# A change to a kernel

A Trainium2 kernel in raw Bass. Each change is traced through the code before it is run; then its result is given, and at the end why.

## The inputs

From the reference program:

~~~python
kernel_name = 'mk_flamingo_gated_d1_seqx_r2_3cc987'
~~~

The reference program's inputs, by name, type and shape:

~~~text
x: float32 [8, 512, 1024]
ctx_2048: float32 [8, 512, 1024]
g_xattn: float32 [1]
g_ffn: float32 [1]
L0_xattn_time_decay: float32 [1024]
L0_xattn_time_first: float32 [1024]
L0_ffn_w1: float32 [4096, 1024]
L0_ffn_b1: float32 [4096]
L0_ffn_w2: float32 [1024, 4096]
L0_ffn_b2: float32 [1024]
~~~

## The kernel

This version passes the check below. Parts that the changes do not touch are left out, as marked.

~~~python
import concourse.bass as bass
from concourse import mybir
from contextlib import ExitStack
F32 = mybir.dt.float32
BF16 = mybir.dt.bfloat16
ALU = mybir.AluOpType
ACT = mybir.ActivationFunctionType
AX = mybir.AxisListType.X
RMAX = bass.bass_isa.ReduceOp.max
class Chain:
    def __init__(self, eng, sem):
        self.eng, self.sem, self.base, self.n = eng, sem, 0, 0
# ... lines 13 to 29 left out
    def sync(self):
        self.eng.wait_ge(self.sem, self.base + self.n)
def ge(eng, sem, value):
    if not isinstance(value, int) or value > 0:
        eng.wait_ge(sem, value)
def flamingo_wkv_ffn(nc, x, ctx, g_xattn, g_ffn, time_decay, time_first, w1, b1, w2, b2, out):
    NB, T, D = x.shape
    I = w1.shape[0]
    P = 128
    NT = T // P
    NC = D // P
    NI = I // P
    HALF = D // 2
    CH = NC // 2
    NTB = NB
    G0 = 4
# ... lines 46 to 50 left out
    QMAX, QEPS, LNEPS = 127.0, 1e-8, 1e-5
# ... lines 52 to 56 left out
    def batch_view(t, b):
        return t[bass.ds(b, 1)].rearrange("o (t p) c -> p (o t) c", p=P)
    with ExitStack() as es:
        def sb(name, shape, dt):
            return es.enter_context(nc.sbuf_tensor(name, shape, dt))
        def sem(name):
            return es.enter_context(nc.semaphore(name))
# ... lines 64 to 66 left out
        def words(at, n):
            return arena[:, at:at + n]
        def x_at(b):
            return arena[:, bass.ds(A_W + b * XS, XS)].rearrange("p (t c) -> p t c", t=NT)
        V = [words(i * 2048, 2048).rearrange("p (t c) -> p t c", t=NT) for i in range(4)]
        EK = [words(8192 + i * 2048, 2048).rearrange("p (t c) -> p t c", t=NT) for i in range(2)]
        S_W = T + 2
        STATE = words(12288, 2 * S_W).rearrange("p (a s) -> p a s", a=2)
        ND = [words(13320 + i * 1024, 1024).rearrange("p (a s) -> p a s", a=2) for i in range(2)]
# ... lines 76 to 84 stand in the diff
        W1B = [words(X[4] + 2048 + i * 512, 512).bitcast(BF16) for i in range(2)]
        W1S = [words(a, 512).bitcast(BF16).rearrange("p (c i) -> p c i", c=NC)
               for a in (X[4] + 3072, X[4] + 3584, X[6], X[6] + 512)]
        W2F = words(X[5], I)
        HF = [words(X[4] + i * 2048, 2048) for i in range(4)]
        W2B = [words(X[6] + 1024 + i * 512, 512).bitcast(BF16) for i in range(2)]
        SROW = words(X[6] + 2048, D)
        BROW = words(X[6] + 3072, D)
# ... lines 93 to 97 left out
        w1T0 = sb("w1T0", [P, G0, NC, P], BF16)
        qb = sb("qb", [P, 2, D], BF16)
        identf = sb("identf", [P, P], F32)
        identb = sb("identb", [P, P], BF16)
        hmax = sb("hmax", [P, G0 * NTB + (NI - G0) * NG], F32)
# ... lines 103 to 110 stand in the diff
        cols = sb("cols", [P, 2 * NC + NI], F32)
        td, tf_, b1c = cols[:, 0:NC], cols[:, NC:2 * NC], cols[:, 2 * NC:2 * NC + NI]
        am1, sw1, iw1, sc1 = (sb(n, [P, 2 * G0], F32) for n in ("am1", "sw1", "iw1", "sc1"))
        am2, sw2 = (sb(n, [P, NC], F32) for n in ("am2", "sw2"))
        dec, eu, lsc, lbi = (sb(n, [P, NC], F32) for n in ("dec", "eu", "lsc", "lbi"))
        one = sb("one", [P, 24], F32)
        g2, tg = one[:, 0:2], one[:, 2:4]
        eps_c, magic_c = one[:, 4:5], one[:, 5:6]
        amr, ams, y0, y1, y2c, isx, sx = (one[:, i:i + 1] for i in range(6, 13))
        hmr, hms, sh, ish, tsh, iw2 = (one[:, i:i + 1] for i in range(13, 19))
        psum = es.enter_context(nc.psum_tensor("psum", [P, 8, 512], F32))
        def bank(k):
            return psum[:, k, :]
# ... lines 124 to 137 stand in the diff
        x2_st, x2_st7 = sem("x2_st"), sem("x2_st7")
        v2_ready, r2_ready, am_ready, amr_ready, ylog_ready, q_coef = (
            sem(n) for n in ("v2_ready", "r2_ready", "am_ready", "amr_ready", "ylog_ready", "q_coef"))
        xn_ready, qb_ready, xq_T, xq_ready = (sem(n) for n in ("xn_ready", "qb_ready", "xq_T", "xq_ready"))
        mm1, gelu, h_max = sem("mm1"), sem("gelu"), sem("h_max")
        h_st = [sem(f"h_st{i}") for i in range(4)]
        w1_ld = [sem(f"w1_ld{i}") for i in range(2)]
        w1_inv, w1_b, w1_T = sem("w1_inv"), sem("w1_b"), sem("w1_T")
        w2_ld = sem("w2_ld")
        w2_inv, w2_b, w2_T, w2_ready = (sem(n) for n in ("w2_inv", "w2_b", "w2_T", "w2_ready"))
        sw2_st, srow_ld, brow_ld = sem("sw2_st"), sem("srow_ld"), sem("brow_ld")
        hm_ready, hmr_ready, h_coef, srow_ok, brow_ok = (
            sem(n) for n in ("hm_ready", "hmr_ready", "h_coef", "srow_ok", "brow_ok"))
        hf_ld = [sem(f"hf_ld{i}") for i in range(4)]
        hn_ready, hq_ready, mm2 = (sem(n) for n in ("hn_ready", "hq_ready", "mm2"))
        x2b_ld = [sem(f"x2b_ld{i}") for i in range(2)]
        x2b_ok, o_ready = sem("x2b_ok"), sem("o_ready")
        o_st = [sem(f"o_st{i}") for i in range(2)]
        dve_own, act_own = sem("dve_own"), sem("act_own")
        act_stat, pool_own = sem("act_stat"), sem("pool_own")
# ... lines 158 to 163 stand in the diff
            def _(sp):
                def load_x(b, par):
                    sp.dma_start(x_at(b), batch_view(x, b)).then_inc(x_ld[par], 16)
                    load_v(b, par)
                def load_v(b, par):
# ... lines 169 to 186 stand in the diff
                    sp.dma_start(batch_view(x2_dram, b), x_at(b)).then_inc(done, 16)
                def next_load(b, par):
                    sp.wait_ge(kv_T, NC * (b + 1))
                    load_x(b + 2, par)
                next_load(0, 0)
                with sp.Fori(0, 2) as it:
                    for k in range(2):
                        b = 2 * it + 1 + k
                        store_x2(b - 1, x2_st)
                        next_load(b, (1 + k) % 2)
# ... lines 197 to 202 stand in the diff
                    sp.wait_ge(gelu, G0 * (tb + 1))
                    for i in range(G0):
                        sp.dma_start(h_dram[bass.ds(2 * tb, 2), :, i, :].rearrange("t p s -> p t s"),
                                     h_ramp(tb)[:, i, :].rearrange("p (t s) -> p t s", t=2)
                                     ).then_inc(h_st[k], 16)
                for tb in range(NTB - 1):
                    store_ramp(tb, tb % 4)
                    if tb == 4:
                        for m in (4, 5):
                            sp.dma_start(W1F[m % 2], w1[m * P:(m + 1) * P, :]).then_inc(w1_ld[m % 2], 16)
# ... lines 213 to 296 left out
            def _(pool):
# ... lines 298 to 305 left out
                def round_weights(dst, src, inv, done):
                    own(nc.gpsimd.tensor_scalar(src, src, inv, MAGIC, ALU.mult, ALU.add))
                    pool.sem_inc(pool_steps, 1)
                    nc.gpsimd.tensor_scalar(dst, src, 1.0, -MAGIC, ALU.mult, ALU.add).then_inc(done, 1)
                def ekv(b, gen, par, hf, tiles):
                    pool.wait_ge(v_ld[2 * par + hf], 16 * gen)
                    for t in tiles:
                        pool.wait_ge(ek_ready, NC * b + NT * hf + t + 1)
                        v = V[2 * par + hf][:, t, :]
                        nc.gpsimd.tensor_tensor(v, v, EK[hf][:, t, :], ALU.mult).then_inc(ekv_ready, 1)
                def divide(n, s):
                    pool.wait_ge(recip, n + 1)
                    nd = ND[s % 2]
                    nc.gpsimd.tensor_tensor(nd[:, 0, :], nd[:, 0, :], nd[:, 1, :], ALU.mult).then_inc(y_ready, 1)
                def batch(b, gen, gen_next, par, last):
                    for s in range(NC):
                        if s < 2:
                            ekv(b, gen, par, 1, (2 * s, 2 * s + 1))
# ... lines 324 to 333 stand in the diff
                    batch(2 * it + 2, it + 2, it + 2, 0, False)
                batch(LAST, NB // 2, None, 1, True)
                pool.wait_ge(am_ready, 1)
                nc.gpsimd.partition_all_reduce(ams, amr, P, RMAX).then_inc(amr_ready, 1)
                def round_w1(m, slot, k):
                    pool.wait_ge(w1_inv, m + 1)
                    ge(pool, w1_T, m - 1)
                    pool.sem_inc(pool_steps, 1)
                    round_weights(W1B[slot], W1F[slot], iw1[:, G0 + k:G0 + k + 1], w1_b)
                def round_w2(u, r, slot, k):
                    pool.wait_ge(w2_inv, r + 1)
                    ge(pool, w2_T, u - 1)
                    pool.sem_inc(pool_steps, 1)
# ... lines 347 to 378 left out
            def _(act):
                own = Chain(act, act_own)
                stat = Lagged(act, act_stat)
                def apart():
                    act.sem_inc(act_steps, 1)
                def x_sums(b, gen, par, tiles):
                    act.wait_ge(x_ld[par], 16 * gen)
                    for t in tiles:
                        k = stat.slot()
                        apart()
                        stat.count(nc.scalar.activation(qb[:, k, :], x_at(b)[:, t, :], ACT.Identity, scale=-1.0 / D,
                                                        accum_out=nm[:, NT * par + t:NT * par + t + 1]))
                def x_squares(b, par, tiles):
                    for t in tiles:
                        c = NT * par + t
                        k = stat.slot()
                        apart()
                        stat.count(nc.scalar.activation(qb[:, k, :], x_at(b)[:, t, :], ACT.Square, bias=nm[:, c:c + 1],
# ... lines 397 to 403 stand in the diff
                def exp_k(b, par, hf, tiles):
                    act.wait_ge(x_coef, b + 1)
                    ge(act, kv_T, NC * (b - 1) + CH * (hf + 1))
                    apart()
                    for t in tiles:
                        c = NT * par + t
                        nc.scalar.activation(EK[hf][:, t, :], x_at(b)[:, t, hf * HALF:(hf + 1) * HALF], ACT.Exp,
                                             scale=rstd[:, c:c + 1], bias=kb[:, c:c + 1]).then_inc(ek_ready, 1)
                def x2_sums(b, tiles):
                    act.wait_ge(x2_ready, NC * (b + 1))
                    for t in tiles:
                        k = stat.slot()
                        apart()
                        stat.count(nc.scalar.activation(qb[:, k, :], x_at(b)[:, t, :], ACT.Identity, scale=-1.0 / D,
                                                        accum_out=nm2[:, bass.ds(NT * b + t, 1)]))
                def x2_square(b, t):
                    stat.sync()
                    if t:
                        act.wait_ge(x2_max, NT * b + t)
                    apart()
                    nc.scalar.activation(SQ, x_at(b)[:, t, :].rearrange("p (a s) -> p a s", a=2), ACT.Square,
                                         bias=nm2[:, bass.ds(NT * b + t, 1)],
                                         accum_out=ss2[:, bass.ds(NT * b + t, 1)]).then_inc(x2_sq, 1)
                def reciprocal(n, s):
                    den = ND[s % 2][:, 1, :]
                    act.wait_ge(nd_ready, n + 1)
                    own(nc.scalar.activation(den, den, ACT.Ln, scale=lsc[:, s:s + 1]))
                    nc.scalar.activation(den, den, ACT.Exp, scale=-1.0, bias=lbi[:, s:s + 1]).then_inc(recip, 1)
                def batch(b, gen_next, par, first, last):
                    for s in range(NC):
                        reciprocal(NC * b + s, s)
                        if s < 2:
                            exp_k(b, par, 1, (2 * s, 2 * s + 1))
                        if s == 0 and not last:
                            x_sums(b + 1, gen_next, 1 - par, ACT_TILES)
                        if s == 1 and not last:
                            x_squares(b + 1, 1 - par, ACT_TILES)
                        if s == 2 and not first:
                            x2_sums(b - 1, (0, 1, 2))
                        if s == 2 and not last:
                            x_rsqrt(b + 1, 1 - par)
                        if s == 3 and not first:
                            x2_sums(b - 1, (3,))
                        if s == 4 and not last:
# ... lines 448 to 458 stand in the diff
                own(nc.scalar.activation(dec[:, :], td[:, :], ACT.Exp))
                nc.scalar.activation(dec[:, :], dec[:, :], ACT.Exp, scale=-1.0).then_inc(const_ok, 1)
                nc.scalar.activation(eu[:, :], tf_[:, :], ACT.Exp).then_inc(const_ok, 1)
                own(nc.scalar.activation(lsc[:, :], lbi[:, :], ACT.Exp))
                exp_k(0, 0, 0, range(NT))
                batch(0, 1, 0, True, False)
# ... lines 465 to 478 stand in the diff
                act.wait_ge(amr_ready, 2)
                own(nc.scalar.activation(y0, ams, ACT.Ln))
# ... lines 481 to 485 left out
                def ramp_gelu(tb, i):
                    act.wait_ge(mm1, G0 * tb + i + 1)
                    apart()
                    nc.scalar.activation(h_ramp(tb)[:, i, :], bank(i), ACT.Gelu, scale=sc1[:, i:i + 1],
                                         bias=b1c[:, i:i + 1]).then_inc(gelu, 1)
                act.wait_ge(x2_st, 16 * 7)
                act.wait_ge(x2_st7, 16)
# ... lines 493 to 498 stand in the diff
                        normalise(NT * tb + i + AHEAD)
                for tb in (NTB - 2, NTB - 1):
# ... lines 501 to 504 left out
                def group_gelu(q, jj, tg):
# ... lines 506 to 508 left out
                    act.wait_ge(h_st[tg], 2 * 16 * G0 + 16 * (j - G0))
# ... lines 510 to 526 left out
            def _(dve):
# ... lines 528 to 542 left out
                def residual(b, n, s):
                    dve.wait_ge(y_T, n + 1)
                    xs = x_at(b)[:, :, s * P:(s + 1) * P]
                    nc.vector.scalar_tensor_tensor(out=xs, in0=bank(4 + s % 2).rearrange("p (t c) -> p t c", t=NT),
                                                   scalar=tg[:, 0:1], in1=xs, op0=ALU.mult, op1=ALU.add
                                                   ).then_inc(x2_ready, 1)
# ... lines 549 to 553 left out
                def x_coefs(b, par):
                    c = slice(NT * par, NT * par + NT)
                    dve.wait_ge(x_r0, b + 1)
                    own(nc.vector.tensor_scalar(rt[:, c], ss[:, c], 1.0 / D, LNEPS, ALU.mult, ALU.add))
# ... lines 558 to 580 stand in the diff
                                            ).then_inc(x2_max, 1)
                def batch(b, gen_next, par, first, last):
                    for s in range(NC):
                        n = NC * b + s
                        scan(n, s)
                        if s >= 2:
                            residual(b, n - 2, s - 2)
# ... lines 588 to 651 stand in the diff
                    tb_x = arena[:, bass.ds(A_W + k * D, D)]
# ... lines 653 to 664 stand in the diff
                    round_x(k + 2, 2)
# ... lines 666 to 682 stand in the diff
                round_x(3, 3)
# ... lines 684 to 701 stand in the diff
                    nc.vector.tensor_copy(W1S[slot], bank_t(6 + slot % 2)).then_inc(w1_ready, 1)
                def prep_w2(r):
                    dve.wait_ge(w2_ld, 16 * (r + 1))
                    c = bass.ds(r, 1)
                    own(nc.vector.tensor_reduce(am2[:, c], W2F, axis=AX, op=ALU.max, apply_absolute_value=True))
                    w_scales_last = w_scales(am2[:, c], sw2[:, c], iw2)
                    w_scales_last.then_inc(w2_inv, 1)
                W2_LINKS = 2
# ... lines 710 to 725 stand in the diff
                    nc.vector.tensor_reduce(hmax[:, bass.ds(RAMP_GELU + g, 1)], HST[tg_], axis=AX, op=ALU.max,
                                            apply_absolute_value=True).then_inc(h_max, 1)
                def turn_dve(q, jj, last):
# ... lines 729 to 746 left out
                with dve.Fori(1, NQ - 1) as q:
                    own.enter(G0 * W1_LINKS + W2_LINKS, q - 1)
# ... lines 749 to 754 stand in the diff
                nc.vector.tensor_reduce(hmr, hmax[:, :], axis=AX, op=ALU.max).then_inc(hm_ready, 1)
                dve.wait_ge(hmr_ready, 1)
# ... lines 757 to 764 stand in the diff
                        dve.wait_ge(mm2, 2 * (B - 1))
                    nc.vector.tensor_scalar(HQ[par][:, 8 * k:8 * k + 8, :],
                                            HF[k].rearrange("p (i s) -> p i s", i=8), -MAGIC, None, ALU.add
                                            ).then_inc(hq_ready, 1)
                def finish(B, tt):
                    dve.wait_ge(mm2, 2 * B + tt + 1)
                    own(nc.vector.tensor_tensor(T2B[tt].rearrange("p (a s) -> p a s", a=2),
                                                psum[:, 2 * tt:2 * tt + 2, :],
                                                SROW.rearrange("p (a s) -> p a s", a=2), ALU.mult))
                    dve.wait_ge(x2b_ok, 2 * B + tt + 1)
# ... lines 775 to 780 stand in the diff
                finish(0, 0)
                finish(0, 1)
                with dve.Fori(0, (NB2 - 2) // 2) as it:
                    own.enter(4, it)
# ... lines 785 to 794 left out
            def _(pe):
                def transposes(dst, src, n, ident):
                    for i in range(n):
# ... lines 798 to 813 stand in the diff
                                          lambda t: src[:, t, cc * P:(cc + 1) * P], NT, identf[:, :])
                    last.then_inc(kv_T, 1)
# ... lines 816 to 820 left out
                def batch(b, par, first, last):
                    for s in range(NC):
                        if s < NC - 1:
                            kv_transpose(b, par, s + 1)
                        elif not last:
# ... lines 826 to 843 stand in the diff
                    pe.wait_ge(w1_ready, G0 + m - 1)
                    transposes(lambda c: bank_t(6 + slot)[:, c, :], lambda c: W1B[slot][:, c * P:(c + 1) * P], NC,
                               identb[:, :]).then_inc(w1_T, 1)
                def ramp_product(tb, i):
                    ge(pe, gelu, G0 * (tb - 1) + i + 1)
                    for c in range(NC):
                        last = nc.tensor.matmul(bank(i), w1T0[:, i, c, :], xqT(tb)[:, c, :],
                                                start=(c == 0), stop=(c == NC - 1))
                    last.then_inc(mm1, 1)
                def ramp(tb, more):
                    pe.wait_ge(xq_ready, NT * (tb + 1))
# ... lines 855 to 869 stand in the diff
                ramp(NTB - 1, False)
                def w2_transpose(u, slot):
                    pe.wait_ge(w2_b, u + 1)
                    ge(pe, w2_ready, u - 1)
                    transposes(lambda c: bank_t(4 + slot)[:, c, :], lambda c: W2B[slot][:, c * P:(c + 1) * P], NC,
                               identb[:, :]).then_inc(w2_T, 1)
                def group_product(q, jj, tg_):
                    j = G0 * q + jj
                    g = NG * (j - G0) + tg_
                    if tg_ == 0:
                        pe.wait_ge(w1_ready, j + 1)
                    pe.wait_ge(gelu, RAMP_GELU + g - 1)
                    for c in range(NC):
                        for h in range(2):
                            last = nc.tensor.matmul(bank(2 * (tg_ % 2) + h), W1S[jj][:, c, :],
# ... lines 885 to 903 left out
                def block_product(B, par):
                    for tt in range(2):
                        ge(pe, o_ready, 2 * (B - 1) + tt + 1)
                        for i in range(NI):
                            if tt == 0 and i % 8 == 0:
                                pe.wait_ge(hq_ready, 4 * B + i // 8 + 1)
                            for h in range(2):
                                last = nc.tensor.matmul(bank(2 * tt + h), HQ[par][:, i, tt * P:(tt + 1) * P],
# ... lines 912 to 938 left out
~~~

## The check

Each version is built for the chip and then run in the instruction-level simulator with its race detector on. The run must end, and the outputs must be finite and agree with the reference within bounds. A version can fail by a data race, a semaphore race, a deadlock, NaN or inf, wrong values, a read of memory that it has not written, or a refusal by the build. The simulator fills memory that was never written with NaN and refuses most reads of bytes that still belong to an earlier tile. The race detector takes semaphore waits and drains, with what follows from them, as order. Queue order serves between TensorE's matmuls and transposes, except in the row-tile case below; on another engine it does not order a compute instruction's write after an earlier compute instruction's read, whatever the distance. It also counts as data races, when nothing orders them, two engines on one PSUM bank and 32-partition quadrant, reads included; two matmuls from different row tiles of one tiling mode into one bank and quadrant; and two Pool instructions in which different Q7 cores both read or both write the same 16 partitions, the cores being counted from each operand's start partition. A wait on an engine's compute instruction covers its earlier compute instructions. Most reads of SBUF or PSUM bytes last written under another tensor's name are refused, padding included.

## Change 1, to the kernel above

~~~diff
--- before.py
+++ after.py
@@ -76,9 +76,9 @@
         def xqT(tb):
             return arena[:, bass.ds(tb * 2048, 2048)].bitcast(BF16).rearrange("p (c s) -> p c s", c=NC)
         HQ = [words(i * 4096, 4096).bitcast(BF16).rearrange("p (i s) -> p i s", i=NI) for i in range(2)]
+        W1F0 = [words(i * D, D) for i in range(G0)]
+        W1B0 = [words(8192 + i * 512, 512).bitcast(BF16) for i in range(G0)]
         X = [A_W + b * XS for b in range(NB)]
-        W1F0 = [words(X[7] + i * D, D) for i in range(G0)]
-        W1B0 = [words(X[6] + i * 512, 512).bitcast(BF16) for i in range(G0)]
         ROWS = words(X[6] + 2048, P)
         W2T = words(X[0], 4 * XS).bitcast(BF16).rearrange("p (i h) -> p i h", i=NI)
         W1F = [words(X[4] + i * D, D) for i in range(2)]
@@ -103,8 +103,8 @@
         nm, ss, lv, rstd, rt, kb = (sb(n, [P, 2 * NT], F32) for n in
                                         ("nm", "ss", "lv", "rstd", "rt", "kb"))
         DVE_TILES, ACT_TILES = range(NT // 2), range(NT // 2, NT)
-        bns = sb("bns", [P, len(DVE_TILES), 12], F32)
-        bnm = sb("bnm", [P, len(DVE_TILES), 2], F32)
+        bns = sb("bns", [P, NT, 12], F32)
+        bnm = sb("bnm", [P, NT, 2], F32)
         NTT = NB * NT
         nm2, ss2, mx2, rs2, tq2, qs, qo = (sb(n, [P, NTT], F32) for n in
                                            ("nm2", "ss2", "mx2", "rs2", "tq2", "qs", "qo"))
@@ -124,14 +124,18 @@
         def bank_t(k):
             return psum[:, k, :].bitcast(BF16).rearrange("p (c i) -> p c i", c=NC)
         SQ = psum[:, 6:8, :]
+        SQ_LAST = (SQ, psum[:, 4:6, :])
         ident_f, ident_ok = sem("ident_f"), sem("ident_ok")
         const_ld, rows_zero, rows_T, w1a_ld = sem("const_ld"), sem("rows_zero"), sem("rows_T"), sem("w1a_ld")
+        g_ld = sem("g_ld")
+        x0_ld = [sem(f"x0_ld{t}") for t in range(NT)]
         x_ld = [sem(f"x_ld{i}") for i in range(2)]
         v_ld = [sem(f"v_ld{i}") for i in range(4)]
-        memset_ok, const_dve, const_ok = sem("memset_ok"), sem("const_dve"), sem("const_ok")
+        tanh_ok, memset_ok, const_dve, const_ok = sem("tanh_ok"), sem("memset_ok"), sem("const_dve"), sem("const_ok")
         w1a_inv, w1a_b, w1a_t, w1_ready = sem("w1a_inv"), sem("w1a_b"), sem("w1a_t"), sem("w1_ready")
         bn_ready, x_r0, x_coef = sem("bn_ready"), sem("x_r0"), sem("x_coef")
-        ek_ready, ekv_ready = sem("ek_ready"), sem("ekv_ready")
+        ek_ready, ekv_ready, ekv_dve = sem("ek_ready"), sem("ekv_ready"), sem("ekv_dve")
+        bn2_ready = sem("bn2_ready")
         kv_T, scans, nd_ready, recip, y_ready, y_T, x2_ready = (
             sem(n) for n in ("kv_T", "scans", "nd_ready", "recip", "y_ready", "y_T", "x2_ready"))
         x2_sq, x2_max = sem("x2_sq"), sem("x2_max")
@@ -158,6 +162,7 @@
         act_steps, pool_steps, dve_steps = sem("act_steps"), sem("pool_steps"), sem("dve_steps")
         RAMP_GELU = G0 * NTB
         LAST = NB - 1
+        EKV_DVE = (2, 3)
         AHEAD = NT + 2
         with nc.Block() as block:
             @block.sync
@@ -169,18 +174,19 @@
                     for hf in range(2):
                         sp.dma_start(V[2 * par + hf], batch_view(ctx, b)[:, :, hf * HALF:(hf + 1) * HALF]
                                      ).then_inc(v_ld[2 * par + hf], 16)
-                sp.dma_start(x_at(0), batch_view(x, 0)).then_inc(x_ld[0], 16)
-                for i in range(G0):
-                    sp.dma_start(W1F0[i], w1[i * P:(i + 1) * P, :]).then_inc(w1a_ld, 16)
-                load_v(0, 0)
+                def load_x0(t):
+                    sp.dma_start(x_at(0)[:, t, :], x[0, t * P:(t + 1) * P, :]).then_inc(x0_ld[t], 16)
+                load_x0(0)
+                for i, g in enumerate((g_xattn, g_ffn)):
+                    sp.dma_start(g2[:, i:i + 1], g.rearrange("(a n) -> a n", a=1).to_broadcast([P, 1])
+                                 ).then_inc(g_ld, 16)
+                for t in range(1, NT):
+                    load_x0(t)
                 sp.wait_ge(rows_zero, 1)
                 sp.dma_start(ROWS[0:NC, :], time_decay.rearrange("(c p) -> c p", p=P)).then_inc(const_ld, 16)
                 sp.dma_start(ROWS[NC:2 * NC, :], time_first.rearrange("(c p) -> c p", p=P)).then_inc(const_ld, 16)
                 sp.dma_start(ROWS[2 * NC:2 * NC + NI, :], b1.rearrange("(i p) -> i p", p=P)).then_inc(const_ld, 16)
-                sp.dma_start(g2[:, 0:1], g_xattn.rearrange("(a n) -> a n", a=1).to_broadcast([P, 1])
-                             ).then_inc(const_ld, 16)
-                sp.dma_start(g2[:, 1:2], g_ffn.rearrange("(a n) -> a n", a=1).to_broadcast([P, 1])
-                             ).then_inc(const_ld, 16)
+                load_v(0, 0)
                 load_x(1, 1)
                 def store_x2(b, done):
                     sp.wait_ge(x2_ready, NC * (b + 1))
@@ -197,6 +203,9 @@
                 store_x2(4, x2_st)
                 next_load(5, 1)
                 store_x2(5, x2_st)
+                sp.wait_ge(kv_T, NC * LAST)
+                for i in range(G0):
+                    sp.dma_start(W1F0[i], w1[i * P:(i + 1) * P, :]).then_inc(w1a_ld, 16)
                 store_x2(6, x2_st)
                 store_x2(7, x2_st7)
                 def store_ramp(tb, k):
@@ -324,10 +333,12 @@
                         if s in (5, 6) and not last:
                             ekv(b + 1, gen_next, 1 - par, 0, (2 * s - 10, 2 * s - 9))
                         divide(NC * b + s, s)
-                for i in range(G0):
-                    pool.wait_ge(w1a_inv, i + 1)
-                    round_weights(W1B0[i], W1F0[i], iw1[:, i:i + 1], w1a_b)
-                ekv(0, 1, 0, 0, range(NT))
+                        if last and s >= CH:
+                            i = s - CH
+                            pool.wait_ge(w1a_inv, i + 1)
+                            pool.wait_ge(kv_T, NC * LAST + CH)
+                            round_weights(W1B0[i], W1F0[i], iw1[:, i:i + 1], w1a_b)
+                ekv(0, 1, 0, 0, (0, 1))
                 batch(0, 1, 1, 0, False)
                 with pool.Fori(0, (NB - 2) // 2) as it:
                     batch(2 * it + 1, it + 1, it + 2, 1, False)
@@ -397,7 +408,8 @@
                                                         accum_out=ss[:, c:c + 1]))
                 def x_rsqrt(b, par):
                     c = slice(NT * par, NT * par + NT)
-                    stat.sync()
+                    if not isinstance(b, int) or b > 0:
+                        stat.sync()
                     act.wait_ge(bn_ready, b + 1)
                     own(nc.scalar.activation(lv[:, c], ss[:, c], ACT.Ln, scale=1.0 / D, bias=eps_c))
                     nc.scalar.activation(rstd[:, c], lv[:, c], ACT.Exp, scale=-0.5).then_inc(x_r0, 1)
@@ -448,11 +460,9 @@
                             exp_k(b + 1, 1 - par, 0, range(NT))
                         if s in (3, 4, 5, 6) and not first:
                             x2_square(b - 1, s - 3)
-                act.wait_ge(const_ld, 80)
-                own(nc.scalar.activation(tg, g2, ACT.Tanh))
+                act.wait_ge(g_ld, 32)
+                nc.scalar.activation(tg, g2, ACT.Tanh).then_inc(tanh_ok, 1)
                 nc.scalar.preload_act_table_set("natural_log_exp_and_others")
-                x_sums(0, 1, 0, ACT_TILES)
-                x_squares(0, 0, ACT_TILES)
                 act.wait_ge(memset_ok, 1)
                 x_rsqrt(0, 0)
                 act.wait_ge(const_dve, 1)
@@ -465,14 +475,22 @@
                 with act.Fori(0, (NB - 2) // 2) as it:
                     own.enter(2 * (NC + 1), it)
                     stat.enter(2 * (2 * len(ACT_TILES) + NT), it)
-                    batch(2 * it + 1, it + 2, 1, False, False)
+                    batch(2 * it + 1, it + 1, 1, False, False)
                     batch(2 * it + 2, it + 2, 0, False, False)
                 own.leave((NB - 2) // 2)
                 stat.leave((NB - 2) // 2)
                 batch(LAST, None, 1, False, True)
-                x2_sums(LAST, range(NT))
+                x2_sums(LAST, (0,))
+                stat.sync()
                 for t in range(NT):
-                    x2_square(LAST, t)
+                    c = NT * LAST + t
+                    if t == 1:
+                        act.wait_ge(bn2_ready, 1)
+                    if t >= 2:
+                        act.wait_ge(x2_max, c - 1)
+                    nc.scalar.activation(SQ_LAST[t % 2], x_at(LAST)[:, t, :].rearrange("p (a s) -> p a s", a=2),
+                                         ACT.Square, bias=nm2[:, c:c + 1], accum_out=ss2[:, c:c + 1]
+                                         ).then_inc(x2_sq, 1)
                 act.wait_ge(v2_ready, 1)
                 own(nc.scalar.activation(rs2[:, :], tq2[:, :], ACT.Ln))
                 nc.scalar.activation(rs2[:, :], rs2[:, :], ACT.Exp, scale=-0.5).then_inc(r2_ready, 1)
@@ -493,6 +511,7 @@
                 act.wait_ge(q_coef, 1)
                 for k in range(AHEAD):
                     normalise(k)
+                act.wait_ge(q_coef, 2)
                 with act.Fori(0, NTB - 2) as tb:
                     for i in range(G0):
                         ramp_gelu(tb, i)
@@ -558,23 +577,50 @@
                     newton(rstd[:, c], rt[:, c], lv[:, c])
                     own(nc.vector.tensor_tensor(kb[:, c], nm[:, c], rstd[:, c], ALU.mult))
                     nc.vector.tensor_scalar(kb[:, c], kb[:, c], -SHIFT, None, ALU.add).then_inc(x_coef, 1)
-                def x_bn(b, gen, par):
-                    dve.wait_ge(x_ld[par], 16 * gen)
-                    for i, t in enumerate(DVE_TILES):
-                        for a in range(2):
-                            last_bn = nc.vector.bn_stats(bns[:, i, 6 * a:6 * a + 6],
-                                                         x_at(b)[:, t, a * HALF:(a + 1) * HALF])
-                            if a:
-                                own(last_bn)
+                def bn_half(b, t, a):
+                    return nc.vector.bn_stats(bns[:, t, 6 * a:6 * a + 6], x_at(b)[:, t, a * HALF:(a + 1) * HALF])
+                def bn_join(tiles):
                     dve.sem_inc(dve_steps, 1)
-                    for i, t in enumerate(DVE_TILES):
-                        last_bn = nc.vector.bn_aggr(bnm[:, i, :], bns[:, i, :])
-                        if i:
-                            own(last_bn)
-                    c = slice(NT * par, NT * par + len(DVE_TILES))
-                    own(nc.vector.tensor_scalar(nm[:, c], bnm[:, :, 0], -1.0, None, ALU.mult))
-                    nc.vector.tensor_scalar(ss[:, c], bnm[:, :, 1], float(D), None, ALU.mult).then_inc(bn_ready, 1)
-                X_LINKS = 6 + 4
+                    for t in tiles:
+                        last_bn = nc.vector.bn_aggr(bnm[:, t, :], bns[:, t, :])
+                    own(last_bn)
+                def x_bn(b, gen, par, tiles):
+                    if gen is not None:
+                        dve.wait_ge(x_ld[par], 16 * gen)
+                    for t in tiles:
+                        if gen is None:
+                            dve.wait_ge(x0_ld[t], 16)
+                        bn_half(b, t, 0)
+                        last_bn = bn_half(b, t, 1)
+                    own(last_bn)
+                    bn_join(tiles)
+                    c = slice(NT * par, NT * par + len(tiles))
+                    own(nc.vector.tensor_scalar(nm[:, c], bnm[:, 0:len(tiles), 0], -1.0, None, ALU.mult))
+                    nc.vector.tensor_scalar(ss[:, c], bnm[:, 0:len(tiles), 1], float(D), None, ALU.mult
+                                            ).then_inc(bn_ready, 1)
+                X_LINKS = 6 + 3
+                X2_BN = range(1, NT)
+                def x2_bn(a):
+                    dve.wait_ge(x2_ready, NC * LAST + CH * (a + 1))
+                    for t in X2_BN:
+                        last_bn = bn_half(LAST, t, a)
+                    if a:
+                        own(last_bn)
+                        bn_join(X2_BN)
+                        nc.vector.tensor_scalar(nm2[:, NT * LAST + 1:NTT], bnm[:, 1:NT, 0], -1.0, None, ALU.mult
+                                                ).then_inc(bn2_ready, 1)
+                def w_scales(am, sw, inv):
+                    own(nc.vector.tensor_scalar(sw, am, 1.0 / QMAX, QEPS, ALU.mult, ALU.max))
+                    dve.sem_inc(dve_steps, 1)
+                    return nc.vector.reciprocal(inv, sw)
+                def prep_w1a(i):
+                    dve.wait_ge(w1a_ld, 16 * G0)
+                    own(nc.vector.tensor_reduce(am1[:, i:i + 1], W1F0[i], axis=AX, op=ALU.max,
+                                                apply_absolute_value=True))
+                    w_scales(am1[:, i:i + 1], sw1[:, i:i + 1], iw1[:, i:i + 1]).then_inc(w1a_inv, 1)
+                def evict_w1a(i):
+                    dve.wait_ge(w1a_t, i + 1)
+                    nc.vector.tensor_copy(w1T0[:, i], bank_t(i)).then_inc(w1_ready, 1)
                 def x2_largest(b, t):
                     dve.wait_ge(x2_sq, NT * b + t + 1)
                     nc.vector.tensor_reduce(mx2[:, bass.ds(NT * b + t, 1)], SQ, axis=mybir.AxisListType.XY, op=ALU.max
@@ -588,64 +634,67 @@
                         elif not first:
                             residual(b - 1, n - 2, s + NC - 2)
                         if s == 0 and not last:
-                            x_bn(b + 1, gen_next, 1 - par)
+                            x_bn(b + 1, gen_next, 1 - par, DVE_TILES)
                         if s == 3 and not last:
                             x_coefs(b + 1, 1 - par)
+                        if last and 1 <= s <= G0:
+                            prep_w1a(s - 1)
                         if s >= 4 and not first:
                             x2_largest(b - 1, s - 4)
+                        if last and s == CH + 2:
+                            x2_bn(0)
                 own(nc.vector.memset(eps_c, LNEPS))
                 own(nc.vector.memset(STATE[:, :, :], 0.0))
                 nc.vector.memset(magic_c, MAGIC).then_inc(memset_ok, 1)
-                def w_scales(am, sw, inv):
-                    own(nc.vector.tensor_scalar(sw, am, 1.0 / QMAX, QEPS, ALU.mult, ALU.max))
-                    dve.sem_inc(dve_steps, 1)
-                    return nc.vector.reciprocal(inv, sw)
-                x_bn(0, 1, 0)
-                dve.wait_ge(w1a_ld, 16 * G0)
-                for i in range(G0):
-                    own(nc.vector.tensor_reduce(am1[:, i:i + 1], W1F0[i], axis=AX, op=ALU.max,
-                                                apply_absolute_value=True))
-                    w_scales(am1[:, i:i + 1], sw1[:, i:i + 1], iw1[:, i:i + 1]).then_inc(w1a_inv, 1)
-                    if i == 1:
-                        x_coefs(0, 0)
+                x_bn(0, None, 0, range(NT))
                 dve.wait_ge(rows_T, 1)
                 own(nc.vector.tensor_copy(cols[:, :], bank(3)[:, 0:2 * NC + NI]))
                 own(nc.vector.tensor_scalar(lbi[:, :], tf_[:, :], 0.0, -1.0, ALU.max, ALU.mult))
                 own(nc.vector.tensor_scalar(lbi[:, :], lbi[:, :], -UCAP, SHIFT, ALU.max, ALU.add))
                 nc.vector.tensor_scalar(tf_[:, :], tf_[:, :], UCAP, None, ALU.min).then_inc(const_dve, 1)
-                for i in range(G0):
-                    dve.wait_ge(w1a_t, i + 1)
-                    nc.vector.tensor_copy(w1T0[:, i], bank_t(4 + i)).then_inc(w1_ready, 1)
+                x_coefs(0, 0)
+                dve.wait_ge(v_ld[0], 16)
+                for t in EKV_DVE:
+                    dve.wait_ge(ek_ready, t + 1)
+                    nc.vector.tensor_tensor(V[0][:, t, :], V[0][:, t, :], EK[0][:, t, :], ALU.mult
+                                            ).then_inc(ekv_dve, 1)
                 dve.wait_ge(const_ok, 2)
+                dve.wait_ge(tanh_ok, 1)
                 batch(0, 1, 0, True, False)
                 with dve.Fori(0, (NB - 2) // 2) as it:
                     own.enter(2 * X_LINKS, it)
-                    batch(2 * it + 1, it + 2, 1, False, False)
+                    batch(2 * it + 1, it + 1, 1, False, False)
                     batch(2 * it + 2, it + 2, 0, False, False)
                 own.leave((NB - 2) // 2)
                 batch(LAST, None, 1, False, True)
                 N = NC * NB
                 residual(LAST, N - 2, NC - 2)
                 residual(LAST, N - 1, NC - 1)
+                x2_bn(1)
                 for t in range(NT):
-                    x2_largest(LAST, t)
+                    dve.wait_ge(x2_sq, NT * LAST + t + 1)
+                    nc.vector.tensor_reduce(mx2[:, NT * LAST + t:NT * LAST + t + 1], SQ_LAST[t % 2],
+                                            axis=mybir.AxisListType.XY, op=ALU.max).then_inc(x2_max, 1)
                 nc.vector.tensor_scalar(tq2[:, :], ss2[:, :], 1.0 / D, LNEPS, ALU.mult, ALU.add).then_inc(v2_ready, 1)
+                dve.wait_ge(v2_ready, 1)
+                dve.wait_ge(x2_max, NTT)
+                own(nc.vector.reciprocal(qo[:, :], tq2[:, :]))
+                own(nc.vector.tensor_tensor(qo[:, :], qo[:, :], mx2[:, :], ALU.mult))
+                nc.vector.tensor_reduce(amr, qo[:, :], axis=AX, op=ALU.max).then_inc(am_ready, 1)
+                evict_w1a(0)
+                dve.wait_ge(amr_ready, 1)
+                nc.vector.tensor_scalar(ams, ams, (QMAX * QEPS) ** 2, None, ALU.max).then_inc(amr_ready, 1)
                 dve.wait_ge(r2_ready, 1)
                 newton(rs2[:, :], tq2[:, :], qs[:, :])
-                own(nc.vector.tensor_tensor(qo[:, :], rs2[:, :], rs2[:, :], ALU.mult))
-                dve.wait_ge(x2_max, NTT)
-                own(nc.vector.tensor_tensor(qo[:, :], qo[:, :], mx2[:, :], ALU.mult))
-                nc.vector.tensor_reduce(amr, qo[:, :], axis=AX, op=ALU.max).then_inc(am_ready, 1)
-                dve.wait_ge(amr_ready, 1)
-                nc.vector.tensor_scalar(ams, ams, (QMAX * QEPS) ** 2, None, ALU.max).then_inc(amr_ready, 1)
                 dve.wait_ge(ylog_ready, 1)
                 newton(y0, ams, y1)
                 own(nc.vector.tensor_scalar(isx, y0, QMAX, None, ALU.mult))
+                own(nc.vector.tensor_scalar(qs[:, :], rs2[:, :], isx, None, ALU.mult))
+                nc.vector.tensor_tensor(qo[:, :], nm2[:, :], qs[:, :], ALU.mult).then_inc(q_coef, 1)
                 own(nc.vector.tensor_tensor(y2c, y0, ams, ALU.mult))
                 own(nc.vector.tensor_scalar(sx, y2c, 1.0 / QMAX, None, ALU.mult))
-                own(nc.vector.tensor_scalar(qs[:, :], rs2[:, :], isx, None, ALU.mult))
-                own(nc.vector.tensor_scalar(sc1[:, 0:G0], sw1[:, 0:G0], sx, None, ALU.mult))
-                nc.vector.tensor_tensor(qo[:, :], nm2[:, :], qs[:, :], ALU.mult).then_inc(q_coef, 1)
+                nc.vector.tensor_scalar(sc1[:, 0:G0], sw1[:, 0:G0], sx, None, ALU.mult).then_inc(q_coef, 1)
+                evict_w1a(1)
                 def round_x(k, t):
                     dve.wait_ge(xn_ready, k + 1)
                     ge(dve, xq_T, k - 1)
@@ -653,12 +702,19 @@
                     nc.vector.tensor_scalar(qb[:, t % 2, :], tb_x, MAGIC, -MAGIC, ALU.add, ALU.add).then_inc(qb_ready, 1)
                 def evict_x(tb, t):
                     dve.wait_ge(xq_T, NT * tb + t + 1)
-                    nc.vector.tensor_copy(xqT(tb)[:, :, t * P:(t + 1) * P], bank_t(4 + t % 2)).then_inc(xq_ready, 1)
+                    nc.vector.tensor_copy(xqT(tb)[:, :, t * P:(t + 1) * P], bank_t(4 + t)).then_inc(xq_ready, 1)
                 def ramp_max(tb, i):
                     c = G0 * tb + i
                     dve.wait_ge(gelu, c + 1)
                     nc.vector.tensor_reduce(hmax[:, bass.ds(c, 1)], h_ramp(tb)[:, i, :], axis=AX, op=ALU.max,
                                             apply_absolute_value=True).then_inc(h_max, 1)
+                def prep_w1(m, slot, k, gen):
+                    col = G0 + k
+                    dve.wait_ge(w1_ld[slot], 16 * gen)
+                    own(nc.vector.tensor_reduce(am1[:, col:col + 1], W1F[slot], axis=AX, op=ALU.max,
+                                                apply_absolute_value=True))
+                    own(w_scales(am1[:, col:col + 1], sw1[:, col:col + 1], iw1[:, col:col + 1]))
+                    nc.vector.tensor_scalar(sc1[:, col:col + 1], sw1[:, col:col + 1], sx, None, ALU.mult).then_inc(w1_inv, 1)
                 def ramp(tb, more):
                     k = NT * (tb + 1)
                     evict_x(tb + 1, 0)
@@ -666,17 +722,21 @@
                     evict_x(tb + 1, 1)
                     round_x(k + 3, 3)
                     ramp_max(tb, 0)
-                    ramp_max(tb, 1)
                     evict_x(tb + 1, 2)
                     if more:
                         round_x(k + 4, 0)
+                    ramp_max(tb, 1)
                     evict_x(tb + 1, 3)
                     if more:
                         round_x(k + 5, 1)
+                    else:
+                        prep_w1(0, 0, 0, 1)
+                        prep_w1(1, 1, 1, 1)
                     ramp_max(tb, 2)
                     ramp_max(tb, 3)
                 round_x(0, 0)
                 round_x(1, 1)
+                evict_w1a(2)
                 evict_x(0, 0)
                 round_x(2, 2)
                 evict_x(0, 1)
@@ -684,18 +744,12 @@
                 evict_x(0, 2)
                 round_x(4, 0)
                 evict_x(0, 3)
+                evict_w1a(3)
                 round_x(5, 1)
                 with dve.Fori(0, NTB - 2) as tb:
                     ramp(tb, True)
                 dve.wait_ge(h_st[0], 2 * 16 * G0)
                 ramp(NTB - 2, False)
-                def prep_w1(m, slot, k, gen):
-                    col = G0 + k
-                    dve.wait_ge(w1_ld[slot], 16 * gen)
-                    own(nc.vector.tensor_reduce(am1[:, col:col + 1], W1F[slot], axis=AX, op=ALU.max,
-                                                apply_absolute_value=True))
-                    own(w_scales(am1[:, col:col + 1], sw1[:, col:col + 1], iw1[:, col:col + 1]))
-                    nc.vector.tensor_scalar(sc1[:, col:col + 1], sw1[:, col:col + 1], sx, None, ALU.mult).then_inc(w1_inv, 1)
                 W1_LINKS = 3
                 def evict_w1(m, slot):
                     dve.wait_ge(w1_T, m + 1)
@@ -710,16 +764,12 @@
                 def evict_w2(u, r, k):
                     dve.wait_ge(w2_T, u + 1)
                     nc.vector.tensor_copy(W2T[:, 8 * k:8 * k + 8, bass.ds(r * P, P)], bank_t(4 + k % 2)).then_inc(w2_ready, 1)
-                prep_w1(0, 0, 0, 1)
-                prep_w1(1, 1, 1, 1)
                 ramp_max(NTB - 1, 0)
                 evict_w1(0, 0)
                 ramp_max(NTB - 1, 1)
                 evict_w1(1, 1)
                 ramp_max(NTB - 1, 2)
                 ramp_max(NTB - 1, 3)
-                dve.wait_ge(brow_ld, 16)
-                nc.vector.tensor_scalar(BROW, BROW, tg[:, 1:2], None, ALU.mult).then_inc(brow_ok, 1)
                 def group_max(q, jj, tg_):
                     g = NG * (G0 * (q - 1) + jj) + tg_
                     dve.wait_ge(gelu, RAMP_GELU + g + 1)
@@ -749,6 +799,8 @@
                     for jj in range(G0):
                         turn_dve(q, jj, False)
                 own.leave(NQ - 2)
+                dve.wait_ge(brow_ld, 16)
+                nc.vector.tensor_scalar(BROW, BROW, tg[:, 1:2], None, ALU.mult).then_inc(brow_ok, 1)
                 for jj in range(G0):
                     turn_dve(NQ - 1, jj, True)
                 dve.wait_ge(h_max, RAMP_GELU + NG * (NI - G0))
@@ -757,8 +809,6 @@
                 own(nc.vector.tensor_scalar(sh, hms, 1.0 / QMAX, QEPS, ALU.mult, ALU.max))
                 nc.vector.reciprocal(ish, sh).then_inc(h_coef, 1)
                 own(nc.vector.tensor_tensor(tsh, sh, tg[:, 1:2], ALU.mult))
-                dve.wait_ge(srow_ld, 16)
-                nc.vector.tensor_scalar(SROW, SROW, tsh, None, ALU.mult).then_inc(srow_ok, 1)
                 def round_h(B, k, par):
                     dve.wait_ge(hn_ready, 4 * B + k + 1)
                     if not isinstance(B, int) or B >= 2:
@@ -775,6 +825,8 @@
                     nc.vector.tensor_tensor(X2B[tt], X2B[tt], T2B[tt], ALU.add).then_inc(o_ready, 1)
                 for k in range(4):
                     round_h(0, k, 0)
+                dve.wait_ge(srow_ld, 16)
+                nc.vector.tensor_scalar(SROW, SROW, tsh, None, ALU.mult).then_inc(srow_ok, 1)
                 for k in range(4):
                     round_h(1, k, 1)
                 dve.wait_ge(srow_ok, 1)
@@ -798,16 +850,12 @@
                         last = nc.tensor.transpose(dst(i), src(i), ident)
                     return last
                 pe.wait_ge(ident_ok, 1)
-                pe.wait_ge(const_ld, 80)
+                pe.wait_ge(const_ld, 48)
                 transposes(lambda i: bank(3)[:, 0:P], lambda i: ROWS, 1, identf[:, :]).then_inc(rows_T, 1)
-                for i in range(G0):
-                    pe.wait_ge(w1a_b, i + 1)
-                    transposes(lambda c: bank_t(4 + i)[:, c, :], lambda c: W1B0[i][:, c * P:(c + 1) * P], NC,
-                               identb[:, :]).then_inc(w1a_t, 1)
                 def kv_transpose(b, par, c):
                     n, hf, cc = NC * b + c, c // CH, c % CH
                     if cc == 0:
-                        pe.wait_ge(ekv_ready, NC * b + NT * (hf + 1))
+                        pe.wait_ge(ekv_ready, NC * b + NT * (hf + 1) - len(EKV_DVE))
                     ge(pe, nd_ready, n - 1)
                     for a, src in enumerate((V[2 * par + hf], EK[hf])):
                         last = transposes(lambda t: bank(2 * (c % 2) + a)[:, t * P:(t + 1) * P],
@@ -826,18 +874,23 @@
                             kv_transpose(b + 1, 1 - par, 0)
                         if not (first and s == 0):
                             y_transpose(NC * b + s - 1, s - 1)
+                pe.wait_ge(ekv_dve, len(EKV_DVE))
                 kv_transpose(0, 0, 0)
-                pe.wait_ge(w1_ready, G0)
                 batch(0, 0, True, False)
                 with pe.Fori(0, (NB - 2) // 2) as it:
                     batch(2 * it + 1, 1, False, False)
                     batch(2 * it + 2, 0, False, False)
                 batch(LAST, 1, False, True)
                 y_transpose(NC * NB - 1, 1)
+                pe.wait_ge(nd_ready, NC * NB)
+                for i in range(G0):
+                    pe.wait_ge(w1a_b, i + 1)
+                    transposes(lambda c: bank_t(i)[:, c, :], lambda c: W1B0[i][:, c * P:(c + 1) * P], NC,
+                               identb[:, :]).then_inc(w1a_t, 1)
                 def xq_transpose(k, t):
                     pe.wait_ge(qb_ready, k + 1)
-                    ge(pe, xq_ready, k - 1)
-                    transposes(lambda c: bank_t(4 + t % 2)[:, c, :], lambda c: qb[:, t % 2, c * P:(c + 1) * P], NC,
+                    ge(pe, xq_ready, k - 3)
+                    transposes(lambda c: bank_t(4 + t)[:, c, :], lambda c: qb[:, t % 2, c * P:(c + 1) * P], NC,
                                identb[:, :]).then_inc(xq_T, 1)
                 def w1_transpose(m, slot):
                     pe.wait_ge(w1_b, m + 1)
@@ -855,15 +908,14 @@
                     for i in range(G0):
                         ramp_product(tb, i)
                         if more:
-                            if i < 3:
-                                xq_transpose(NT * (tb + 1) + i, i)
-                            if i == 2:
-                                xq_transpose(NT * (tb + 1) + 3, 3)
+                            for t in ((0, 1), (2,), (3,), ())[i]:
+                                xq_transpose(NT * (tb + 1) + t, t)
                         elif i in (1, 2):
                             w1_transpose(i - 1, i - 1)
-                pe.wait_ge(x2_ready, NC * NB)
+                pe.wait_ge(x2_max, NTT)
                 for t in range(NT):
                     xq_transpose(t, t)
+                pe.wait_ge(w1_ready, G0)
                 ramp(0, True)
                 with pe.Fori(1, NTB - 1) as tb:
                     ramp(tb, True)
~~~

### Trace

1. The diff, in order.
- W1F0 moves to arena words 0..4095, W1B0 to 8192..10239.
- bns and bnm grow to NT tiles. SQ_LAST adds banks 4:6.
- New semaphores are g_ld, x0_ld[4], tanh_ok, ekv_dve and bn2_ready, with EKV_DVE=(2,3).
- SP splits the x load of batch 0, moves the gates to g_ld, and moves the w1 loads after kv_T 56.
- Pool rounds w1a inside the last batch; its first ekv does tiles 0 and 1 only.
- ACT drops the batch-0 statistics, changes gen_next, rewrites the last squares and waits q_coef 2.
- DVE gets new bn code, X_LINKS=9, x2_bn, prep_w1a, evict_w1a from banks 0-3, ekv on two tiles, a new amax formula, evict_x from bank 4+t, and moved prep_w1, BROW and SROW work.
- PE waits const_ld 48, subtracts 2 from the ekv_ready waits, moves the w1a transposes to the end, and spreads xq over four banks.

2. W1F0. D=1024, T=512, NT=4, NC=8. Words 0..4095 are V[0] and V[1], the even-parity context. Does batch 6 still read them? SP waits `kv_T, NC * LAST` = 56, which is the last transpose of batch 6. Batch 7 uses V[2] and V[3]. Closed. The old home X[7] is no longer shared with W1F0.

3. W1B0 lies on EK[0]. Batch 7 reads EK[0] in c=0..3, ending at kv_T 60. Pool waits `NC * LAST + CH` = 60. Pool's own earlier ekv reads precede those PE transposes through ekv_ready. ACT writes only EK[1] afterwards. Closed.

4. xqT(0) covers W1F0[0..1], xqT(1) covers W1F0[2..3], xqT(4) covers W1B0. evict_x(0,0) follows evict_w1a(2), which waits w1a_t 3, so Pool has finished weights 0..2. evict_w1a(3) waits w1a_t 4 and stands before any xqT(1) or xqT(4) write. Closed.

5. x_ld generations. Batch 0 now increments x0_ld only. The first increment of x_ld[0] is batch 2. In the loop, `batch(2 * it + 1, it + 1, ...)` at it=0 waits 16 for batch 2, and at it=2 waits 48 for batch 6. Parity 1: batch 3 waits 32 at it=0, batch 7 waits 64 at it=2. v_ld keeps its old counts and Pool keeps its old gens. ACT reads x_at(0) in exp_k without waiting x0_ld; it waits x_coef 1, and DVE waited all four x0_ld before that.

6. ekv counts. Pool gives 2 for batch 0 half 0, then 4 per half: 2, 6, 10, 14. The PE waits are 4-2, 8-2, 12-2, 16-2. These match. PE also waits ekv_dve 2 before the first transpose. DVE waits v_ld[0] and ek_ready 3 and 4, which ACT supplies without needing later DVE work: const_dve and x_coef are both issued earlier on DVE.

7. Bank 3 at the start. rows_T puts data there and kv_transpose(0,0,1) rewrites it. The removed `pe.wait_ge(w1_ready, G0)` used to order this. Now ekv_dve 2 follows the owned copy into cols. Closed. Gates: DVE waits tanh_ok before residual reads tg, and ACT waits g_ld 32 for two DMAs. The three row DMAs give const_ld 48.

8. Chain counts. x_bn now owns last_bn, the aggr and nm, which is 3 links; `X_LINKS = 6 + 3` agrees. ACT's loop count of 2*(NC+1) is 8 reciprocals plus one rsqrt per batch, unchanged. The stat count per iteration is unchanged, and the start falls from 8 to 4, the same slot parity. Pool uses own only outside its batch loop.

9. prep_w1a in the last batch at s=1..4 waits w1a_ld 64. SP needs x2_ready 48 (batch 6, s=1) and kv_T 56 (batch 6, s=6), both earlier. Pool at s=4 waits w1a_inv 1 and kv_T 60; PE issues c=3 of batch 7 at s=2. No cycle.

10. x2_bn(0) at s=6 waits x2_ready 60; residual 4 of batch 7 has just made it 61 in order. x2_bn(1) waits 64. Its own(last_bn) covers both halves before the aggr. nm2[29:32] takes three values from bnm[:,1:4,0], with the same sign as the ACT sums.

11. SQ_LAST. t=0 on banks 6:8: ACT waited x2_ready 64, and DVE's residuals follow x2_largest(6,3). t=1 on banks 4:6: bn2_ready comes after all residual reads and therefore after the y transposes. t=2 waits x2_max 29, the reduce of t=0; t=3 waits 30. Column 28 is ready after stat.sync. PE waits x2_max 32 before xq writes banks 4..7. Closed.

12. w1a transposes use banks 0..3 after nd_ready 64, so the scans are finished. ramp_product reuses them after w1_ready 4. Could evict_w1a(3) block PE? PE issues all four xq transposes first, needing only qb_ready 1..4, which DVE supplies earlier. No cycle.

13. Amax: reciprocal(tq2)*mx2 replaces rs2²*mx2, the same quantity. tq2 is visible by v2_ready and mx2 by x2_max 32. q_coef 1 covers qs (owned) and qo; q_coef 2 covers sc1. Both increments are DVE's and ordered.

14. xq banks: transpose k waits xq_ready k-3, so eviction k-4, the last user of bank 4+t, is done. qb reuse is guarded by xq_T k-1. In PE's i=0 turn, transposes 0 and 1 need rounds k and k+1, made in the previous DVE ramp. Rounds k+2 and k+3 need normalise after gelu 0 and 1, and those products are issued before transposes 2 and 3. w1_transpose on banks 6 and 7 in ramp(7) follows xq_ready 32.

15. prep_w1 inside ramp(6) waits w1_ld, issued after gelu 20; it writes small columns only. BROW and SROW are scaled later, still signalling once. The consumer of brow_ok is in left-out lines; SROW is ready before `srow_ok` is awaited. The bns and bnm growth is 112 bytes per partition.

16. Nothing was found that fails. The riskiest new access is the ACT square into banks 4:6, closed by `act.wait_ge(bn2_ready, 1)` after DVE's x2_ready 64. The forecast is a pass, with a small doubt over left-out users of brow_ok.

Verdict before the run: it passes the check (chance of passing: 87 in 100).

### Result

The version passed the check.

## Why change 1 passed

A near version deadlocked:

~~~text
DeadlockException: Deadlock detected!
simulate(): machine quiescent with 53 timeline(s) still parked — deadlock:
  core 0 I-1122: parked on SemWait { wait: SyncWait { sync_type: semaphore, id: 134, ant_name: Some("nd_ready"), wait_mode: sem_ge_imm, wait_value: Some(1), wait_reg: None }, receive_overhead_ns: 8 }
  core 0 I-2271: parked on SemWait { wait: SyncWait { sync_type: semaphore, id: 132, ant_name: Some("kv_T"), wait_mode: sem_ge_imm, wait_value: Some(1), wait_reg: None }, receive_overhead_ns: 7 }
[cut]
~~~

From that version to this one:

~~~diff
--- before.py
+++ after.py
@@ -163,4 +163,5 @@
         RAMP_GELU = G0 * NTB
         LAST = NB - 1
+        EKV_DVE = (2, 3)
         AHEAD = NT + 2
         with nc.Block() as block:
@@ -654,5 +655,5 @@
                 x_coefs(0, 0)
                 dve.wait_ge(v_ld[0], 16)
-                for t in (2, 3):
+                for t in EKV_DVE:
                     dve.wait_ge(ek_ready, t + 1)
                     nc.vector.tensor_tensor(V[0][:, t, :], V[0][:, t, :], EK[0][:, t, :], ALU.mult
@@ -855,5 +856,5 @@
                     n, hf, cc = NC * b + c, c // CH, c % CH
                     if cc == 0:
-                        pe.wait_ge(ekv_ready, NC * b + NT * (hf + 1))
+                        pe.wait_ge(ekv_ready, NC * b + NT * (hf + 1) - len(EKV_DVE))
                     ge(pe, nd_ready, n - 1)
                     for a, src in enumerate((V[2 * par + hf], EK[hf])):
@@ -874,5 +875,5 @@
                         if not (first and s == 0):
                             y_transpose(NC * b + s - 1, s - 1)
-                pe.wait_ge(ekv_dve, 2)
+                pe.wait_ge(ekv_dve, len(EKV_DVE))
                 kv_transpose(0, 0, 0)
                 batch(0, 0, True, False)
~~~

The easiest place to break is the handoff of batch 0's first product. Pool's `ekv(0, 1, 0, 0, (0, 1))` raises `ekv_ready` twice, and DVE signals tiles 2 and 3 on `ekv_dve`. `ekv_ready` therefore stays 2 short of the formula for the rest of the kernel. `pe.wait_ge(ekv_ready, NC * b + NT * (hf + 1) - len(EKV_DVE))` asks for 2, 6, 10, 14, which is what Pool gives. `pe.wait_ge(ekv_dve, len(EKV_DVE))` covers DVE's two tiles.

The near version asked for 4 before the first transpose. Pool's third increment needs `ek_ready` 5, from `exp_k(b, par, 1, ...)`. ACT issues that only after `reciprocal`, which waits for `nd_ready` 1. That needs DVE's scan, which likely waits for `kv_T` 1 (its body is left out), and `kv_T` comes from the blocked PE. The message shows waits parked on exactly `nd_ready` 1 and `kv_T` 1. It names no engine, so assigning them to ACT and DVE is likely rather than printed.

The rule comes from the code: a wait's value must be reachable by increments that do not depend on that wait.

The trace in hindsight. The forecast was right. Step 6 decided it: it matched Pool's running counts 2, 6, 10, 14 against the lowered waits and added the separate `ekv_dve` wait. It did not spell out the ring that an unlowered wait would close. Step 8 rests partly on the left-out bodies of `Lagged` and `newton`, and step 15 leaves the consumer of `brow_ok` open. The pass settles both doubts for the simulator only; no chip run is shown.

To carry over. When some of a semaphore's producers move to another engine under a new semaphore, recount every later wait on the old one, since the shortfall persists, and check that the first wait can be met without work that depends on it.
